# Reordering of the attention loop's transposes, P·V product and key evacuation across TensorE and ScalarE

A Trainium2 kernel in raw Bass, reviewed for correctness before it was run.

## The reference

~~~python
import numpy as np
import jax
import jax.numpy as jnp
def _softmax(x, axis=-1):
    return jax.nn.softmax(x, axis=axis)
def _gelu(x):
    return jax.nn.gelu(x, approximate=True)
def _silu(x):
    return jax.nn.silu(x)
def _sigmoid(x):
    return jax.nn.sigmoid(x)
def _layernorm(x, axis=-1, eps=1e-05):
    m = jnp.mean(x, axis=axis, keepdims=True)
    v = jnp.var(x, axis=axis, keepdims=True)
    return (x - m) / jnp.sqrt(v + eps)
def _scatter_add(tgt, idx, src, axis=0):
    return tgt.at[idx].add(src)
def _segment_sum(src, seg, n):
    return jax.ops.segment_sum(src, seg, n)
kernel_name = 'mk_adaln_d1_jaxref_r8_8ffec9'
def setup_inputs(seed: int=0):
    np.random.seed(seed)
    _w = jnp.asarray
    def _L0_attn_setup():
        import jax, jax.numpy as jnp
        import numpy as np
        B, S, HID = (1, 256, 256)
        H, KVH, HD = (32, 8, 64)
        THETA = 10000.0
        def _rotate_half(x):
            x1, x2 = jnp.split(x, 2, axis=-1)
            return jnp.concatenate([-x2, x1], axis=-1)
        def _rope_cos_sin(seq_len, head_dim, theta, dtype):
            inv_freq = 1.0 / theta ** (jnp.arange(0, head_dim, 2, dtype=jnp.float32) / head_dim)
            pos = jnp.arange(seq_len, dtype=jnp.float32)
            freqs = pos[:, None] * inv_freq[None, :]
            emb = jnp.concatenate([freqs, freqs], axis=-1)
            return (jnp.cos(emb).astype(dtype), jnp.sin(emb).astype(dtype))
        key = jax.random.key(seed)
        k0, k1, k2, k3, k4 = jax.random.split(key, 5)
        w = lambda k, shape: jax.random.normal(k, shape, dtype=jnp.float32) * 0.02
        return {'hidden_states': jax.random.normal(k0, (B, S, HID), dtype=jnp.float32), 'Wq': w(k1, (H * HD, HID)), 'Wk': w(k2, (KVH * HD, HID)), 'Wv': w(k3, (KVH * HD, HID)), 'Wo': w(k4, (HID, H * HD))}
    _L0_attn_in = _L0_attn_setup()
    def _L0_ffn_setup():
        import jax, jax.numpy as jnp
        import numpy as np
        TOP_K = 2
        LORA_SCALE = 32.0 / 16.0
        key = jax.random.key(seed)
        ks = jax.random.split(key, 11)
        B, S, D, F, E, R = (4, 128, 256, 704, 8, 16)
        sd, sf = (1.0 / np.sqrt(D), 1.0 / np.sqrt(F))
        return {'x': jax.random.normal(ks[0], (B, S, D), jnp.float32), 'gate_w': jax.random.normal(ks[1], (E, D), jnp.float32) * 0.02, 'w1': jax.random.normal(ks[2], (F, D), jnp.float32) * sd, 'w3': jax.random.normal(ks[3], (F, D), jnp.float32) * sd, 'w2': jax.random.normal(ks[4], (D, F), jnp.float32) * sf, 'a1': jax.random.normal(ks[5], (E, R, D), jnp.float32) * sd, 'b1': jax.random.normal(ks[6], (E, F, R), jnp.float32) * 0.01, 'a3': jax.random.normal(ks[7], (E, R, D), jnp.float32) * sd, 'b3': jax.random.normal(ks[8], (E, F, R), jnp.float32) * 0.01, 'a2': jax.random.normal(ks[9], (E, R, F), jnp.float32) * sf, 'b2': jax.random.normal(ks[10], (E, D, R), jnp.float32) * 0.01}
    _L0_ffn_in = _L0_ffn_setup()
    _L0_c = _w((lambda *s: np.random.randn(*s).astype(np.float32) * 0.05)(2, 256))
    _L0_wmod = _w((lambda *s: np.random.randn(*s).astype(np.float32) * 0.05)(256, 6 * 256) * 256 ** (-0.5))
    _d = {'L0_attn_hidden_states': _L0_attn_in['hidden_states'], 'L0_attn_Wq': _L0_attn_in['Wq'], 'L0_attn_Wk': _L0_attn_in['Wk'], 'L0_attn_Wv': _L0_attn_in['Wv'], 'L0_attn_Wo': _L0_attn_in['Wo'], 'L0_ffn_gate_w': _L0_ffn_in['gate_w'], 'L0_ffn_w1': _L0_ffn_in['w1'], 'L0_ffn_w3': _L0_ffn_in['w3'], 'L0_ffn_w2': _L0_ffn_in['w2'], 'L0_ffn_a1': _L0_ffn_in['a1'], 'L0_ffn_b1': _L0_ffn_in['b1'], 'L0_ffn_a3': _L0_ffn_in['a3'], 'L0_ffn_b3': _L0_ffn_in['b3'], 'L0_ffn_a2': _L0_ffn_in['a2'], 'L0_ffn_b2': _L0_ffn_in['b2'], 'L0_c': _L0_c, 'L0_wmod': _L0_wmod}
    _x0 = _d['L0_attn_hidden_states']
    _d['L0_attn_hidden_states'] = jax.random.normal(jax.random.fold_in(jax.random.key(seed), 1), (2, 512, 256), dtype=_x0.dtype)
    del _x0
    return _d
def reference(L0_attn_hidden_states, L0_attn_Wq, L0_attn_Wk, L0_attn_Wv, L0_attn_Wo, L0_ffn_gate_w, L0_ffn_w1, L0_ffn_w3, L0_ffn_w2, L0_ffn_a1, L0_ffn_b1, L0_ffn_a3, L0_ffn_b3, L0_ffn_a2, L0_ffn_b2, L0_c, L0_wmod):
    def _L0_attn_ref(hidden_states, Wq, Wk, Wv, Wo):
        import jax, jax.numpy as jnp
        import numpy as np
        B, S, HID = (1, 256, 256)
        H, KVH, HD = (32, 8, 64)
        THETA = 10000.0
        def _rotate_half(x):
            x1, x2 = jnp.split(x, 2, axis=-1)
            return jnp.concatenate([-x2, x1], axis=-1)
        def _rope_cos_sin(seq_len, head_dim, theta, dtype):
            inv_freq = 1.0 / theta ** (jnp.arange(0, head_dim, 2, dtype=jnp.float32) / head_dim)
            pos = jnp.arange(seq_len, dtype=jnp.float32)
            freqs = pos[:, None] * inv_freq[None, :]
            emb = jnp.concatenate([freqs, freqs], axis=-1)
            return (jnp.cos(emb).astype(dtype), jnp.sin(emb).astype(dtype))
        b, s, _ = hidden_states.shape
        dtype = hidden_states.dtype
        q = (hidden_states @ Wq.T).reshape(b, s, H, HD).transpose(0, 2, 1, 3)
        k = (hidden_states @ Wk.T).reshape(b, s, KVH, HD).transpose(0, 2, 1, 3)
        v = (hidden_states @ Wv.T).reshape(b, s, KVH, HD).transpose(0, 2, 1, 3)
        cos, sin = _rope_cos_sin(s, HD, THETA, dtype)
        apply_rope = lambda x: x * cos + _rotate_half(x) * sin
        q = apply_rope(q)
        k = apply_rope(k)
        groups = H // KVH
        k = jnp.repeat(k, groups, axis=1)
        v = jnp.repeat(v, groups, axis=1)
        scale = 1.0 / jnp.sqrt(jnp.asarray(HD, dtype=dtype))
        logits = jnp.einsum('bhqd,bhkd->bhqk', q, k) * scale
        causal = jnp.tril(jnp.ones((s, s), dtype=bool))
        logits = jnp.where(causal, logits, jnp.finfo(dtype).min)
        attn = jax.nn.softmax(logits, axis=-1)
        out = jnp.einsum('bhqk,bhkd->bhqd', attn, v)
        out = out.transpose(0, 2, 1, 3).reshape(b, s, H * HD)
        return out @ Wo.T
    def _L0_ffn_ref(x, gate_w, w1, w3, w2, a1, b1, a3, b3, a2, b2):
        import jax, jax.numpy as jnp
        import numpy as np
        TOP_K = 2
        LORA_SCALE = 32.0 / 16.0
        B, S, D = x.shape
        E = gate_w.shape[0]
        xf = x.reshape(B * S, D)
        N = xf.shape[0]
        logits = xf @ gate_w.T
        top_w, top_i = jax.lax.top_k(logits, TOP_K)
        routing = jax.nn.softmax(top_w, axis=-1)
        w_full = jnp.zeros((N, E), x.dtype).at[jnp.arange(N)[:, None], top_i].add(routing)
        base1 = xf @ w1.T
        base3 = xf @ w3.T
        def expert_step(acc, p):
            A1, B1, A3, B3, A2, B2, we = p
            h1 = base1 + xf @ A1.T @ B1.T * LORA_SCALE
            h3 = base3 + xf @ A3.T @ B3.T * LORA_SCALE
            act = jax.nn.silu(h1) * h3
            out = act @ w2.T + act @ A2.T @ B2.T * LORA_SCALE
            return (acc + we[:, None] * out, None)
        init = jnp.zeros((N, D), x.dtype)
        out, _ = jax.lax.scan(expert_step, init, (a1, b1, a3, b3, a2, b2, w_full.T))
        return out.reshape(B, S, D)
    x = L0_attn_hidden_states
    mod = (_silu(L0_c) @ L0_wmod).reshape(L0_c.shape[0], 6, 1, -1)
    sa, ca, ga, sb, cb, gb = (mod[:, 0], mod[:, 1], mod[:, 2], mod[:, 3], mod[:, 4], mod[:, 5])
    ga = (2 * (ga >= 0) - 1) * jnp.maximum(jnp.abs(ga), 0.25)
    gb = (2 * (gb >= 0) - 1) * jnp.maximum(jnp.abs(gb), 0.25)
    h = _layernorm(x, axis=-1) * (1 + ca) + sa
    x = x + ga * _L0_attn_ref(h, L0_attn_Wq, L0_attn_Wk, L0_attn_Wv, L0_attn_Wo)
    h = _layernorm(x, axis=-1) * (1 + cb) + sb
    x = x + gb * _L0_ffn_ref(h, L0_ffn_gate_w, L0_ffn_w1, L0_ffn_w3, L0_ffn_w2, L0_ffn_a1, L0_ffn_b1, L0_ffn_a3, L0_ffn_b3, L0_ffn_a2, L0_ffn_b2)
    return x
_drawn_inputs = setup_inputs
def setup_inputs(seed=0):
    import zlib
    import numpy as np
    out = dict(_drawn_inputs(seed))
    spreads = {}
    factors = {'L0_attn_Wq': 8.0,
     'L0_attn_Wk': 8.0,
     'L0_attn_Wv': 6.683,
     'L0_attn_Wo': 6.551,
     'L0_ffn_gate_w': 4.434,
     'L0_ffn_a1': 6.479,
     'L0_ffn_b1': 6.477,
     'L0_ffn_a3': 6.693,
     'L0_ffn_b3': 6.772,
     'L0_ffn_a2': 6.681,
     'L0_ffn_b2': 6.727}
    for name, (base, spread) in spreads.items():
        noise = np.random.default_rng([zlib.crc32(name.encode()), seed]).standard_normal(out[name].shape)
        drawn = base * np.exp(spread * noise) if base else spread * noise
        out[name] = jnp.asarray(drawn.astype(out[name].dtype))
    for name, factor in factors.items():
        out[name] = (out[name] * factor).astype(out[name].dtype)
    return out
~~~

## The kernel before

This version passed the check below.

Parts that the change does not touch are left out, as marked.

~~~python
from contextlib import ExitStack
import numpy as np
import concourse.bass as bass
from concourse import mybir
F32 = mybir.dt.float32
F16 = mybir.dt.float16
F32R = mybir.dt.float32r
ALU = mybir.AluOpType
ACT = mybir.ActivationFunctionType
AX = mybir.AxisListType
P = 128
B, S, D = 2, 512, 256
H, KVH, HD = 32, 8, 64
F, E, R = 704, 8, 16
T = S // P
DK = D // P
G = H // KVH
GROUPS = B * KVH
HEADS = B * H
QKV = (G + 2) * HD
ROT = (G + 1) * HD
FT = -(-F // P)
EPS = 1e-5
SHIFT_UNIT = 64.0
SHIFT_BIAS = 4.0 * HD ** 0.5 / SHIFT_UNIT
MASKED = -1.0e30
KEY_OFF = [0, 512, 896, 1152]
PROBS = 1280
LORA_SCALE = 2.0
def wait(eng, sem, value):
    if isinstance(value, int) and value < 1:
        return
    eng.wait_ge(sem, value)
def wait_apart(eng, sem, value, passed):
    wait(eng, sem, value)
    eng.sem_inc(passed, 1)
def block_kernel(nc, x, wqkv, wo, cos, sin, cT, wmod, w1T, w3T, w2T, gateT, a1T, a3T, b1T, b3T, a2T, b2T, out):
    ctx = ExitStack()
    with ctx:
        def sb(name, shape, dt=F32):
            return ctx.enter_context(nc.sbuf_tensor(name, shape, dt))
        def sem(name):
            return ctx.enter_context(nc.semaphore(name))
        ps = ctx.enter_context(nc.psum_tensor("ps", [P, 8, 512], F32))
# ... lines 45 to 73 left out
        def at_sb(name, shape, dt=F32):
            return attention_buffers.enter_context(nc.sbuf_tensor(name, shape, dt))
# ... lines 76 to 145 left out
        s1_done, maxed, m_ready = sem("s1_done"), sem("maxed"), sem("m_ready")
        st_done, exp_done, sel_done, ph_ready, pl_ready = (
            sem(k) for k in ("st_done", "exp_done", "sel_done", "ph_ready", "pl_ready"))
        pv_done, rsum_ready, normed = sem("pv_done"), sem("rsum_ready"), sem("normed")
        ot_done, ot_evac, op_done, op_added = (sem(k) for k in ("ot_done", "ot_evac", "op_done", "op_added"))
# ... lines 151 to 195 left out
        def _(pe):
# ... lines 197 to 215 left out
            def project(g, w, b, t, bank):
# ... lines 217 to 219 left out
                mm.then_inc(proj_done, 1)
            def tk(g, par):
                pe.wait_ge(kh_ready, g + 1)
                pe.wait_ge(kl_ready, g + 1)
# ... lines 224 to 228 left out
            def tq(par, item, ab, done):
                for t in range(T):
                    mm = pe.transpose(ps[:, T_BANK, t * 64:(t + 1) * 64].bitcast(F16), form(par, item, t, ab), ident16[:, :])
                mm.then_inc(done, 1)
            def ta(m, par, item):
                pe.wait_ge(qh_ready, m + 1)
                tq(par, item, 0, ta_done)
# ... lines 236 to 239 left out
            def s1(m, mpar, kpar, f):
                bank = S1_BANK + (mpar + f) % 2
                wait(pe, maxed, 3 * m + f - 1)
                off = 0
                for qt in ([3], [2], [0, 1])[f]:
# ... lines 245 to 248 left out
                mm.then_inc(s1_done, 1)
            def st(n, npar, kpar, f):
                bank = ST_BANK + (npar + f) % 2
                wait(pe, exp_done, 3 * n + f - 1)
                off = 0
                for kt in ([0], [1], [2, 3])[f]:
                    w = S - kt * P
                    for ab in range(2):
                        mm = pe.matmul(ps[:, bank, off:off + w], kT[:, kpar, ab, kt * P:(kt + 1) * P],
                                       qT[:, npar, ab, kt * P:S], start=(ab == 0), stop=(ab == 1))
                    off += w
                mm.then_inc(st_done, 1)
            def pv(n, npar, g, vpar):
                pe.wait_ge(ph_ready, n + 1)
                pe.wait_ge(pl_ready, n + 1)
                pe.wait_ge(v_ready, g + 1)
                wait(pe, normed, n)
                for qt in range(T):
                    at = qt * (HD + 1)
                    for kt in range(qt + 1):
                        c = KEY_OFF[kt] + (qt - kt) * P
                        first, last = kt == 0, kt == qt
                        pe.matmul(ps[:, PV_BANK, at:at + HD + 1], ph[:, npar, c:c + P], vh[:, vpar, kt, :],
                                  start=first, stop=False)
                        pe.matmul(ps[:, PV_BANK, at:at + HD], ph[:, npar, c:c + P], vl[:, vpar, kt, :],
                                  start=False, stop=False)
                        mm = pe.matmul(ps[:, PV_BANK, at:at + HD + 1], pl[:, npar, c:c + P], vh[:, vpar, kt, :],
                                       start=False, stop=last)
                mm.then_inc(pv_done, 1)
            def ot(pair, p, bank):
                pe.wait_ge(normed, 2 * pair + 2)
                for t in range(T):
                    mm = pe.transpose(ps[:, bank, t * P:(t + 1) * P], on[:, p, t, :], ident[:, :])
                mm.then_inc(ot_done, 1)
            def op(gg, g, par, t, bank):
                pe.wait_ge(ot_evac, 2 * gg + 2)
                for p in range(2):
                    mm = pe.matmul(ps[:, bank, 0:D], oT[:, par, p, t * P:(t + 1) * P],
                                   wo_sb[:, 2 * g + p, :], start=(p == 0), stop=(p == 1))
                mm.then_inc(op_done, 1)
            M0, M1 = MISC_BANK, MISC_BANK + 1
            pe.wait_ge(ld_w0, 16)
            for t in range(T):
                if t == 0:
                    pe.wait_ge(hT_ready, 2)
                if t >= 2:
                    pe.wait_ge(rope_done, t - 1)
                project(0, 0, 0, t, MISC_BANK + t % 2)
                if t == 1:
                    transpose_rows(1, 2, xn2, xnT_mm, T)
            pe.wait_ge(ld_mod2, 32)
            pe.wait_ge(mod_sb, 1)
            modulation(range(4, 12))
            pe.wait_ge(hT_ready, 2 * B)
            for t in range(T - 1):
                pe.wait_ge(rope_done, t + 3)
                project(1, 0, 1, t, MISC_BANK + t % 2)
            tk(0, 0)
            pe.wait_ge(tk_evac, 1)
            ta(0, 0, 0)
            pe.wait_ge(ta_evac, 1)
            for f in range(3):
                s1(0, 0, 0, f)
            ta(1, 0, 1)
            pe.wait_ge(g_wide, 2)
            for i in range(4 * B):
                kind, b, k = i // 4, (i // 2) % 2, i % 2
                wd = (gwide if kind == 0 else gwide2)[:, 2 * b + k, :]
                mm = pe.transpose(ps[:, 2 + i // 4, (i % 4) * P:(i % 4 + 1) * P], wd, ident[:, :])
            mm.then_inc(g_mm, 1)
            pe.wait_ge(ta_evac, 2)
            tb(0, 0, 0)
            pe.wait_ge(g_ready, 2)
            pe.wait_ge(ld_w, 16 * (KVH - 1))
            pe.wait_ge(ld_wo, 16)
            def group(g, b, known=None):
                gg, par = 2 * g + b, b
                before = known if known is not None else 2
                after = GROUPS - 1 - known if known is not None else 2
                for j in range(G):
                    n, jp = 4 * gg + j, j % 2
                    more1, more2 = after > 0 or j < 3, after > 0 or j < 2
                    par1, item1 = (par, j + 1) if j < 3 else (1 - par, 0)
                    par2, item2 = (par, j + 2) if j < 2 else (1 - par, j - 2)
                    pe.wait_ge(tb_evac, n + 1)
                    if more1:
                        pe.wait_ge(ta_evac, n + 2)
                        if j == 3:
                            pe.wait_ge(tk_evac, gg + 2)
                    for f in range(3):
                        if f == 2:
                            if j == 2 and after:
                                tk(gg + 1, 1 - par)
                            elif more2:
                                ta(n + 2, par2, item2)
                        if more1:
                            s1(n + 1, 1 - jp, par1, f)
                        st(n, jp, par, f)
                    if j == 0 and before > 1:
                        if after > 0:
                            pe.wait_ge(rope_done, 4 * gg + 7)
                        op(gg - 2, g - 1, par, 2, M1)
                    if j == 1 and before > 1:
                        pe.wait_ge(op_added, 4 * gg - 5)
                        op(gg - 2, g - 1, par, 3, M1)
                    if j == 2 and before > 0:
                        if after > 0:
                            pe.wait_ge(rope_done, 4 * gg + (9 if after > 1 else 8))
                        op(gg - 1, g + b - 1, 1 - par, 0, M0)
                    if j == 3 and before > 0:
                        pe.wait_ge(op_added, 4 * gg - 3)
                        op(gg - 1, g + b - 1, 1 - par, 1 if after else 2, M0)
                    if j > 1 and after == 0:
                        if j == 3:
                            pe.wait_ge(op_added, 4 * gg - 2)
                        op(gg - 1, g + b - 1, 1 - par, 2 * j - 3, M1)
                    if j == 2 and after:
                        pv(n - 1, 1 - jp, gg, par)
                        pe.wait_ge(tk_evac, gg + 2)
                        ta(n + 2, par2, item2)
                    elif more1:
                        if more2:
                            pe.wait_ge(ta_evac, n + 3)
                        tb(n + 1, par1, item1)
                    if j == 0 and after > 0:
                        if before > 0:
                            pe.wait_ge(ot_evac, 2 * gg - 1)
                        else:
                            pe.wait_ge(rope_done, 4 * gg + 7)
                        project(gg + 1, g + b, 1 - b, 3, M0)
                    if j > 0 and after > 1:
                        if j == 1:
                            pe.wait_ge(rope_done, 4 * gg + 8)
                        elif j == 2:
                            if before > 0:
                                pe.wait_ge(ot_evac, 2 * gg)
                        else:
                            pe.wait_ge(rope_done, 4 * gg + 10)
                        project(gg + 2, g + 1, b, j - 1, M0 if j == 1 else M1)
                    if j == 2 and after:
                        pe.wait_ge(ta_evac, n + 3)
                        tb(n + 1, par1, item1)
                    if j == 1 and before > 0:
                        if before > 1:
                            pe.wait_ge(op_added, 4 * gg - 4)
                        else:
                            pe.wait_ge(rope_done, 4 * gg + 7)
                        ot(2 * gg - 1, 1, M1)
                    if j == 3:
                        if before > 0:
                            pe.wait_ge(op_added, 4 * gg - 2 if after else 4 * gg - 1)
                        else:
                            pe.wait_ge(rope_done, 4 * gg + 9)
                        ot(2 * gg, 0, M0)
                    if (before > 0 or j > 0) and not (j == 2 and after):
                        gp, vpar = (gg, par) if j > 0 else (gg - 1, 1 - par)
                        pv(n - 1, 1 - jp, gp, vpar)
            group(0, 0, 0)
            group(0, 1, 1)
            with pe.Fori(1, KVH - 1) as g:
                group(g, 0)
                group(g, 1)
            group(KVH - 1, 0, GROUPS - 2)
            group(KVH - 1, 1, GROUPS - 1)
            L = GROUPS - 1
            pv(HEADS - 1, 1, L, 1)
            pe.wait_ge(ot_evac, 2 * L + 1)
            ot(2 * L + 1, 1, M0)
            for t in range(T):
                pe.wait_ge(op_added, 4 * L - 1 + t)
                op(L, KVH - 1, 1, t, MISC_BANK + t % 2)
            pe.wait_ge(maxed, 3 * HEADS)
            transpose_rows(0, 0, xn_f[:, 0], xnT_mm, B * T)
            def mm3(o, lh, ll, rh, rl, first, last):
                pe.matmul(o, lh, rh, start=first, stop=False)
                pe.matmul(o, lh, rl, start=False, stop=False)
                return pe.matmul(o, ll, rh, start=False, stop=last)
            def gate_logits(b):
                pe.wait_ge(fs["h2"], 2 * (b + 1))
                if b == 0:
                    pe.wait_ge(tb_evac, HEADS)
                else:
                    pe.wait_ge(fs["h2h"], 2 * B)
                for t in range(T):
                    for k in range(DK):
                        mm = pe.matmul(ps[:, 4 + 2 * b, t * E:(t + 1) * E], hT[:, b, k, t * P:(t + 1) * P], gate_sb[:, k, :],
                                       start=(k == 0), stop=(k == DK - 1))
                mm.then_inc(fs["gate_mm"], 1)
            def mask_transposes(b, which):
                for i in which:
                    if i < 2:
                        pe.wait_ge(fs["wide"], 2 * b + i + 1)
                    else:
                        pe.wait_ge(fs[("dwide", "w1", "w2")[i - 2]], b + 1)
                    if i == 0 and b == 0:
                        pe.wait_ge(normed, HEADS)
                    elif i == 1:
                        pe.wait_ge(fs["lg"], b + 1)
                    elif i == 2:
                        pe.wait_ge(fs["mT"], 5 * b + 1)
                    elif i > 2:
                        pe.wait_ge(fs["tm"], 4 * b + i)
                    bank = 4 + 2 * b + ((i + 1) % 2 if i < 3 else i - 3)
                    for t in range(T):
                        mm = pe.transpose(ps[:, bank, t * P:(t + 1) * P], wide[:, i, t, :], ident[:, :])
                    mm.then_inc(fs["mT_mm"], 1)
            def lora_inputs(b):
                pe.wait_ge(fs["h2l"], 2 * (b + 1))
                pe.wait_ge(fs["wl_p"], 3)
                for c in range(2):
                    pe.wait_ge(fs["mT"], 5 * b + 2 + c)
                    for k in range(DK):
                        mm = mm3(ps[:, 4 + 2 * b + c, :], a13_h[:, c, k, :], a13_l[:, c, k, :], hT_h[:, b, k, :], hT_l[:, b, k, :],
                                 k == 0, k == DK - 1)
                    mm.then_inc(fs["t_mm"], 1)
            def h_base(b, f):
                m, i = min(P, F - f * P), b * FT + f
                bank = 2 * (i % 2)
                if i == 0:
                    pe.wait_ge(fs["wl_v"], 1)
                    pe.wait_ge(fs["wl_p"], 1)
                    pe.wait_ge(fs["h2h"], 2)
                elif i == 1:
                    pe.wait_ge(exp_done, 3 * HEADS)
                else:
                    pe.wait_ge(fs["p"], 2 * i - 2)
                if f < 2:
                    pe.wait_ge(fs["h2l"], 2 * (b + 1))
                fc = slice(f * P, f * P + m)
                for c in range(2):
                    for k in range(DK):
                        mm3(ps[0:m, bank + c, :], w13_h[:, c, k, fc], w13_l[:, c, k, fc], hT_h[:, b, k, :], hT_l[:, b, k, :],
# ... lines 481 to 520 left out
            for b in range(B):
                for f in range(FT):
                    if f < FT - 1:
                        if b > 0 or f > 0:
                            h_base(b, f + 1)
                        h_lora(b, f + 1)
                        if b == 0 and f == 1:
                            gate_logits(1)
                    elif b == 0:
                        h_base(1, 0)
                        h_lora(1, 0)
                    h_second(b, f)
                    if f > 0:
                        z_product(b, f - 1, 1)
                    z_product(b, f, 0)
                    if b == 0:
                        if f == 0:
                            pe.wait_ge(op_added, 4 * GROUPS)
                            transpose_rows(1, 6, xn_f[:, 1], xnT_mm, (B + 1) * T)
                        if f == 2:
                            mask_transposes(1, (0, 1, 2))
                        if f == 3:
                            lora_inputs(1)
                        if f == 4:
                            mask_transposes(1, (3, 4))
                z_product(b, FT - 1, 1)
                pe.wait_ge(fs["g"], FT * (b + 1))
                if b == 0:
                    pe.wait_ge(fs["mT"], 5 * B)
                else:
                    pe.wait_ge(fs["og"], 2)
                for i in range(2):
                    for t in range(2 * i, 2 * i + 2):
                        at = (t % 2) * D
                        for f in range(FT):
                            m = min(P, F - f * P)
                            pe.matmul(ps[:, 6 + i, at:at + D], gsum[0:m, f, t * P:(t + 1) * P], w2_sb[0:m, f, :],
                                      start=(f == 0), stop=False)
                        if t == 0:
                            pe.wait_ge(fs["u"], b + 1)
                        mm = pe.matmul(ps[:, 6 + i, at:at + D], uT[:, 1, t * P:(t + 1) * P], b2_sb[:, :],
                                       start=False, stop=True)
                    mm.then_inc(fs["o_mm"], 1)
        @block.scalar
        def _(act):
            act.dma_start(c_sb[:, :, :], cT).then_inc(ld_c, 16)
            xv = x.rearrange("b (t p) d -> p (b t) d", p=P)
            act.dma_start(xs[:, T:2 * T, :], xv[:, T:2 * T, :]).then_inc(ld_x1, 16)
            act.dma_start(wq_sb[:, 0, :, :], wqkv[0]).then_inc(ld_w0, 16)
            act.wait_ge(ld_c, 16)
            act.activation(c_e[:, :, :], c_sb[:, :, :], ACT.Exp, scale=-1.0).then_inc(c_exp, 1)
            def root(b, k):
                act.wait_ge(ln_eps, k)
                act.activation(sd[:, b * T:(b + 1) * T], ve[:, b * T:(b + 1) * T], ACT.Sqrt).then_inc(ln_sqrt, 1)
            def modulate(b, bank0, add, done, base):
                for k in range(DK):
                    act.wait_ge(xnT_mm, base + 2 * b + k + 1)
                    act.activation(hT[:, b, k, :], ps[:, bank0 + k, :], ACT.Identity, bias=modT[:, add + k, b:b + 1],
                                   scale=modT[:, add + 2 + k, b:b + 1]).then_inc(done, 1)
            for b in range(B):
                root(b, b + 1)
                act.wait_ge(mod_add, 1)
                modulate(b, 2 * b, 0, hT_ready, 0)
            def k_high(g, par):
                act.wait_ge(rotk_ready, g + 1)
                act.activation(src[:, par, G, :, :, 0:HD],
                               rot[:, :, G, :].unsqueeze(2).broadcast_to([P, T, 2, HD]), ACT.Copy).then_inc(kh_ready, 1)
            def q_high(m, par, item, g):
                act.wait_ge(rotq_ready, 2 * g + 1 + item // 2)
                act.activation(src[:, par, item, :, 0, :].rearrange("p t (c d) -> p t c d", c=2),
                               rot[:, :, item, :].unsqueeze(2).broadcast_to([P, T, 2, HD]), ACT.Copy).then_inc(qh_ready, 1)
            def v_high(g, par):
                act.wait_ge(rope_done, 4 * g + 4)
                wait(act, pv_done, 4 * g - 4)
                act.activation(vh[:, par, :, 0:HD], ra[:, par, :, ROT:QKV], ACT.Copy).then_inc(vh_ready, 1)
            def tk_out(g, par):
                act.wait_ge(tk_done, g + 1)
                act.activation(kT[:, par, :, :].rearrange("p a s -> p (a s)"), ps[:, T_BANK, :].bitcast(F16), ACT.Copy)\
                   .then_inc(tk_evac, 1)
            def ta_out(m, mpar):
                act.wait_ge(ta_done, m + 1)
                act.activation(qT[:, mpar, 0, :], ps[:, T_BANK, 0:256].bitcast(F16), ACT.Copy).then_inc(ta_evac, 1)
            def exps(n, npar):
                wait(act, pl_ready, n - 1)
                for f in range(3):
                    act.wait_ge(st_done, 3 * n + f + 1)
                    w, off = (512, 384, 384)[f], (0, 512, 896)[f]
                    act.activation(prob[:, npar, off:off + w], ps[:, ST_BANK + (npar + f) % 2, 0:w], ACT.Exp,
                                   scale=HD ** -0.5).then_inc(exp_done, 1)
            def p_high(n, npar):
                act.wait_ge(sel_done, n + 1)
                wait(act, pv_done, n - 1)
                act.activation(ph[:, npar, :], prob[:, npar, :], ACT.Copy).then_inc(ph_ready, 1)
            def w13_high(c):
                if c == 0:
                    act.wait_ge(ld_ffn, 16 * 12)
                    act.wait_ge(proj_done, 4 * GROUPS)
                    act.wait_ge(rotk_ready, GROUPS)
                    act.wait_ge(rotq_ready, 2 * GROUPS)
                    act.wait_ge(v_ready, GROUPS)
                    act.wait_ge(kl_ready, GROUPS)
                    act.wait_ge(ql_ready, HEADS)
                    act.wait_ge(qh_ready, HEADS)
                    act.wait_ge(vh_ready, GROUPS)
                act.activation(w13_h[:, c, :, :], w13_sb[:, c, :, :], ACT.Copy).then_inc(fs["wh"], 1)
            def ot_out(pair, par, p, bank):
                act.wait_ge(ot_done, pair + 1)
                act.activation(oT[:, par, p, :], ps[:, bank, :], ACT.Copy).then_inc(ot_evac, 1)
            act.wait_ge(s_const, 1)
            k_high(0, 0)
            q_high(0, 0, 0, 0)
            tk_out(0, 0)
            q_high(1, 0, 1, 0)
            ta_out(0, 0)
            act.wait_ge(mod_mm, 2)
            for i in range(2):
                act.wait_ge(g_m, i + 1)
                act.activation((gwide, gwide2)[i].rearrange("p (b k) d -> p b k d", b=B),
                               g_abs[:, 2 * i:2 * i + 2, :].rearrange("p k b -> p b k").unsqueeze(3).broadcast_to([P, B, 2, P]),
                               ACT.Copy).then_inc(g_wide, 1)
            ta_out(1, 1)
            q_high(2, 0, 2, 0)
            act.wait_ge(g_mm, 1)
            for i in range(2):
                act.activation(gates[:, 2 * i:2 * i + 2, :].rearrange("p a d -> p (a d)"), ps[:, 2 + i, :],
                               ACT.Copy).then_inc(g_ready, 1)
            def group(g, b, known=None):
                gg, par = 2 * g + b, b
                before = known if known is not None else 2
                after = GROUPS - 1 - known if known is not None else 2
                for j in range(G):
                    n, jp = 4 * gg + j, j % 2
                    exps(n, jp)
                    if j == 2 and after > 0:
                        tk_out(gg + 1, 1 - par)
                    if after > 0 or j < 2:
                        ta_out(n + 2, jp)
                    if j == 1 and after > 0:
                        k_high(gg + 1, 1 - par)
                    if j == 0:
                        v_high(gg, par)
                    p_high(n, jp)
                    if j == 0:
                        q_high(n + 3, par, 3, gg)
                    elif after > 0:
                        q_high(n + 3, 1 - par, j - 1, gg + 1)
                    if j == 1 and before > 0:
                        ot_out(2 * gg - 1, 1 - par, 1, MISC_BANK + 1)
                    if j == 3:
                        ot_out(2 * gg, par, 0, MISC_BANK)
                    if j > 1 and after == 0:
                        w13_high(j - 2)
            group(0, 0, 0)
            group(0, 1, 1)
            with act.Fori(1, KVH - 1) as g:
                group(g, 0)
                group(g, 1)
            group(KVH - 1, 0, GROUPS - 2)
            group(KVH - 1, 1, GROUPS - 1)
            act.activation(b13_h[:, :, :], b13_sb[:, :, :], ACT.Copy).then_inc(fs["wh"], 1)
            act.activation(a13_h[:, :, :, :], a13_sb[:, :, :, :], ACT.Copy).then_inc(fs["wh"], 1)
            def modulate_ffn(b, bank0):
                modulate(b, bank0, 6, fs["h2"], 2 * B)
                for k in range(DK):
                    act.activation(hT_h[:, b, k, :], ps[:, bank0 + k, :], ACT.Identity, bias=modT[:, 6 + k, b:b + 1],
                                   scale=modT[:, 8 + k, b:b + 1]).then_inc(fs["h2h"], 1)
            def tm_high(b):
                for i in range(4):
                    act.wait_ge(fs["tm"], 4 * b + i + 1)
                    act.activation(tm_h[:, b, i, :], tm[:, i, :], ACT.Copy).then_inc(fs["tmh"], 1)
            def masks_out(b, which):
                for i in which:
                    act.wait_ge(fs["mT_mm"], 5 * b + i + 1)
                    bank = 4 + 2 * b + ((i + 1) % 2 if i < 3 else i - 3)
                    act.activation(maskT[b][:, i, :], ps[:, bank, :], ACT.Copy).then_inc(fs["mT"], 1)
            def weights_wide(b):
                act.wait_ge(fs["dv"], b + 1)
                act.activation(fs1[:, 4, :], fs1[:, 3, :], ACT.Exp).then_inc(fs["ex"], 1)
                if b > 0:
                    act.wait_ge(fs["mT_mm"], 5)
                for i, name in enumerate(("w1", "w2")):
                    act.wait_ge(fs["den"], 3 * b + 2 + i)
                    act.activation(wide[:, 3 + i, :, :], fs1[:, 6 + i, :].unsqueeze(2).broadcast_to([P, T, P]), ACT.Copy)\
                       .then_inc(fs[name], 1)
            root(0, B + 1)
            ot_out(2 * GROUPS - 1, 1, 1, MISC_BANK)
            act.wait_ge(proj_done, 4 * GROUPS)
            act.wait_ge(tb_done, HEADS)
            modulate_ffn(0, 0)
            weights_wide(0)
            act.wait_ge(fs["wl_v"], 1)
            act.wait_ge(fs["wl_p"], 1)
            masks_out(0, (0, 1, 2))
            root(1, B + 2)
            tm_high(0)
            masks_out(0, (3, 4))
            for b in range(B):
                for f in range(FT):
                    m = min(P, F - f * P)
                    i = b * FT + f
                    bank = 2 * (i % 2)
                    for s in range(2):
                        act.wait_ge(fs["h_mm"] if s == 0 else fs["d_mm"], 2 * i + 1)
                        wait(act, fs["p"], 2 * i + s - 1)
                        act.activation(sil[0:m, s, :], ps[0:m, bank, :], ACT.Silu).then_inc(fs["silu"], 1)
                        if b == 0 and f == 1 and s == 0:
                            modulate_ffn(1, 6)
                    if b == 0:
                        if f == 2:
                            weights_wide(1)
                            masks_out(1, (0, 1, 2))
                        if f == 3:
                            tm_high(1)
# ... lines 734 to 736 left out
        def _(dve):
# ... lines 738 to 785 left out
            def rope(g, par, t, bank):
                wait(dve, v_ready, g - 1)
                wait(dve, rotk_ready, g - 1)
                wait(dve, rotq_ready, 2 * g - 2)
                dve.wait_ge(proj_done, 4 * g + t + 1)
                dve.tensor_tensor(ra[:, par, t, :], ps[:, bank, 0:QKV], cos_sb[:, t, :], ALU.mult)
# ... lines 792 to 803 left out
            def rotate_key(g, par):
                wait(dve, kh_ready, g)
                wait(dve, kl_ready, g)
                dve.wait_ge(rope_done, 4 * g + 4)
                rotate(par, slice(G, G + 1), rotk_ready)
            def rotate_queries(g, par, half):
                wait(dve, qh_ready, 4 * g - 2 + 2 * half)
                wait(dve, ql_ready, 4 * g - 2 + 2 * half)
                dve.wait_ge(rope_done, 4 * g + 4)
                rotate(par, slice(2 * half, 2 * half + 2), rotq_ready)
# ... lines 814 to 830 left out
            def norm(n, pair, p, half):
# ... lines 832 to 834 left out
                dve.wait_ge(rsum_ready, n + 1)
                wait(dve, ot_done, pair - 1)
                dve.tensor_tensor(on[:, p, :, half * HD:(half + 1) * HD], o[:, :, 0:HD],
                                  rsum[:, :].unsqueeze(2).broadcast_to([P, T, HD]), ALU.mult).then_inc(normed, 1)
# ... lines 839 to 872 left out
            def group(g, b, known=None):
                gg, par = 2 * g + b, b
                before = known if known is not None else 2
                after = GROUPS - 1 - known if known is not None else 2
                for j in range(G):
                    n, jp = 4 * gg + j, j % 2
                    more1, more2 = after > 0 or j < 3, after > 0 or j < 2
                    par1, item1 = (par, j + 1) if j < 3 else (1 - par, 0)
                    par2, item2 = (par, j + 2) if j < 2 else (1 - par, j - 2)
                    if more1:
                        row_max(n + 1, 1 - jp, par1, item1)
                    if before > 0 or j > 1:
                        norm(n - 2, 2 * gg - 1 + j // 2, 1 - j // 2, jp)
                    if more1 and not (j == 2 and after > 0):
                        tb_out(n + 1, 1 - jp)
                    if j < 2 and before > 1:
                        op_add(gg - 2, b, j + 2, M1)
                    if j > 1 and before > 0:
                        op_add(gg - 1, 1 - b, j - 2 if after else 2 * j - 4, M0)
                    if j > 1 and after == 0:
# ... lines 893 to 897 left out
                    if j == 2 and after > 0:
                        tb_out(n + 1, 1 - jp)
                    if j == 0 and after > 0:
                        rope(gg + 1, 1 - par, 3, M0)
# ... lines 902 to 911 left out
            L = GROUPS - 1
# ... lines 913 to 998 left out
            def activation_product(b, f, s):
# ... lines 1000 to 1004 left out
                dve.wait_ge(fs["p"], q + 1)
                wait(dve, fs["z_mm"], q - 1)
                if i > 0:
                    dve.wait_ge(fs["g"], i)
# ... lines 1009 to 1044 left out
        def _(pool):
# ... lines 1046 to 1074 left out
            def q_low(m, par, item):
                pool.wait_ge(qh_ready, m + 1)
                pool.tensor_tensor(src[:, par, item, :, 1, 0:HD], rot[:, :, item, :], src[:, par, item, :, 0, 0:HD],
                                   ALU.subtract).then_inc(ql_ready, 1)
            def causal_zero(n, npar):
                for off, step, need in ((0, 512, 2), (896, 256, 3)):
                    wait_apart(pool, exp_done, 3 * n + need, pool_passed)
                    if step == 512:
                        v = prob[:, npar, 0:1024].rearrange("p (a c) -> p a c", a=2)[:, :, 0:P]
                    else:
                        v = prob[:, npar, 896:1280].rearrange("p (a c) -> p a c", a=3)[:, 0:3:2, :]
                    ins = pool.affine_select(out=v, in_=v, compare_op=ALU.is_ge, fill=0.0, base=0,
                                             pattern=[[0, 2], [1, P]], channel_multiplier=-1)
                ins.then_inc(sel_done, 1)
            def p_low(n, npar):
                pool.wait_ge(ph_ready, n + 1)
                wait(pool, pv_done, n - 1)
                pool.tensor_tensor(pl[:, npar, :], prob[:, npar, :], ph[:, npar, :], ALU.subtract).then_inc(pl_ready, 1)
            k_low(0, 0)
            q_low(0, 0, 0)
            q_low(1, 0, 1)
            def group(g, b, known=None):
                gg, par = 2 * g + b, b
                after = GROUPS - 1 - known if known is not None else 2
                for j in range(G):
                    n, jp = 4 * gg + j, j % 2
                    par2, item2 = (par, j + 2) if j < 2 else (1 - par, j - 2)
                    causal_zero(n, jp)
                    if j < 2 or after > 0:
                        q_low(n + 2, par2, item2)
                    if j == 0:
                        v_low(gg, par)
                    if j == 1 and after > 0:
                        k_low(gg + 1, 1 - par)
                    p_low(n, jp)
            group(0, 0, 0)
            group(0, 1, 1)
# ... lines 1112 to 1145 left out
def kernel(L0_attn_hidden_states, L0_attn_Wq, L0_attn_Wk, L0_attn_Wv, L0_attn_Wo, L0_ffn_gate_w, L0_ffn_w1,
# ... lines 1147 to 1163 left out
    cos = np.concatenate([np.tile(np.concatenate([c1, c1], 1), (1, G + 1)), np.ones((S, HD), np.float32)], 1)
# ... lines 1165 to 1176 left out
    args = [nc.dram_tensor(k, a.shape, mybir.dt.from_np(a.dtype), kind="ExternalInput").ap() for k, a in arrays.items()]
    args.append(nc.dram_tensor("out", (B, S, D), F32, kind="ExternalOutput").ap())
# ... lines 1179 to 1182 left out
~~~

## The change

The change re-times one step of the software-pipelined attention loop. On TensorE, the high-half query transpose now follows the three score fills instead of sitting before the last one. In the step that prepares the next group's keys, the P·V product moves to the end of the step like in every other step. On ScalarE, the key-transpose evacuation is placed between the second and third exponentials, so the shared transpose bank frees sooner and TensorE can start the next query transpose with less waiting.

~~~diff
--- before.py
+++ after.py
@@ -335,16 +335,15 @@
                         pe.wait_ge(ta_evac, n + 2)
                         if j == 3:
                             pe.wait_ge(tk_evac, gg + 2)
                     for f in range(3):
-                        if f == 2:
-                            if j == 2 and after:
-                                tk(gg + 1, 1 - par)
-                            elif more2:
-                                ta(n + 2, par2, item2)
+                        if f == 2 and j == 2 and after:
+                            tk(gg + 1, 1 - par)
                         if more1:
                             s1(n + 1, 1 - jp, par1, f)
                         st(n, jp, par, f)
+                    if j != 2 and more2:
+                        ta(n + 2, par2, item2)
                     if j == 0 and before > 1:
                         if after > 0:
                             pe.wait_ge(rope_done, 4 * gg + 7)
                         op(gg - 2, g - 1, par, 2, M1)
@@ -362,9 +361,8 @@
                         if j == 3:
                             pe.wait_ge(op_added, 4 * gg - 2)
                         op(gg - 1, g + b - 1, 1 - par, 2 * j - 3, M1)
                     if j == 2 and after:
-                        pv(n - 1, 1 - jp, gg, par)
                         pe.wait_ge(tk_evac, gg + 2)
                         ta(n + 2, par2, item2)
                     elif more1:
                         if more2:
@@ -399,9 +397,9 @@
                             pe.wait_ge(op_added, 4 * gg - 2 if after else 4 * gg - 1)
                         else:
                             pe.wait_ge(rope_done, 4 * gg + 9)
                         ot(2 * gg, 0, M0)
-                    if (before > 0 or j > 0) and not (j == 2 and after):
+                    if before > 0 or j > 0:
                         gp, vpar = (gg, par) if j > 0 else (gg - 1, 1 - par)
                         pv(n - 1, 1 - jp, gp, vpar)
             group(0, 0, 0)
             group(0, 1, 1)
@@ -599,11 +597,12 @@
                    .then_inc(tk_evac, 1)
             def ta_out(m, mpar):
                 act.wait_ge(ta_done, m + 1)
                 act.activation(qT[:, mpar, 0, :], ps[:, T_BANK, 0:256].bitcast(F16), ACT.Copy).then_inc(ta_evac, 1)
-            def exps(n, npar):
-                wait(act, pl_ready, n - 1)
-                for f in range(3):
+            def exps(n, npar, fills):
+                if 0 in fills:
+                    wait(act, pl_ready, n - 1)
+                for f in fills:
                     act.wait_ge(st_done, 3 * n + f + 1)
                     w, off = (512, 384, 384)[f], (0, 512, 896)[f]
                     act.activation(prob[:, npar, off:off + w], ps[:, ST_BANK + (npar + f) % 2, 0:w], ACT.Exp,
                                    scale=HD ** -0.5).then_inc(exp_done, 1)
@@ -649,11 +648,12 @@
                 before = known if known is not None else 2
                 after = GROUPS - 1 - known if known is not None else 2
                 for j in range(G):
                     n, jp = 4 * gg + j, j % 2
-                    exps(n, jp)
+                    exps(n, jp, (0, 1))
                     if j == 2 and after > 0:
                         tk_out(gg + 1, 1 - par)
+                    exps(n, jp, (2,))
                     if after > 0 or j < 2:
                         ta_out(n + 2, jp)
                     if j == 1 and after > 0:
                         k_high(gg + 1, 1 - par)
~~~

## The check

The check is the build for the chip, then a run in the instruction-level simulator with its race detector on. The run must end, and the outputs must be finite and agree with the reference within bounds. The ways it can end:

A. it passes
B. a data race: two accesses to the same memory (SBUF, PSUM or DRAM) that nothing orders, a PSUM bank conflict among them
C. a semaphore race: a wait that different increments can meet, or an increment or clear that is not ordered with a wait and can change what the wait sees
D. deadlock or hang: instructions wait on each other for ever, whether the build finds the cycle, the simulator stops, or the run times out
E. NaN or inf turns up in an output or on the way
F. wrong values: finite, but they differ from the reference by more than the check allows
G. a read of memory that was never written or still holds another tile's data, or an access out of bounds
H. the build refuses the kernel: no space, an operand or instruction that the hardware rules do not allow, or a check of the builder such as low-precision accumulation
I. the chip stops the program with an error

## The review, before the run

Notation: step n = 4·gg + j. Semaphore counts are those after the named operation.

**Transpose bank `T_BANK` (most shared resource).** Writers are `tk`, `ta` and `tb` on PE. Readers are `tk_out` and `ta_out` on ACT and `tb_out` on DVE.
- For j ≠ 2, the step opens with `pe.wait_ge(tb_evac, n + 1)`, so tb(n) is drained. Then `ta(n + 2)` runs after the fills, then `pe.wait_ge(ta_evac, n + 3)`, then `tb(n + 1)`.
- For j = 2 with `after`, the order is tk, `pe.wait_ge(tk_evac, gg + 2)`, ta, `ta_evac` n+3, tb.
- The writer sequence is unchanged and every overwrite still has its wait.

**`qT[:, jp, 0]`.** `ta_out(n + 2, jp)` overwrites what st(n) reads. It still follows `exps(n, jp, (2,))`, which waits `st_done` 3n+3. For j ≠ 2 the transpose itself is now also behind st(n, 2) in PE order. This is at least as safe as before.

**`kT[:, 1 - par]`.** The earlier `tk_out` overwrites keys last read by st(4gg−1). That precedes tk in PE order, and ACT has already waited `st_done` 3n+2. At j = 2, s1(n+1) and st(n) use `par`. The first reader of the new keys, at j = 3, waits `tk_evac` gg+2.

**Deadlock, the place deserving least trust.** ACT now blocks on `tk_done` gg+2 before exp(n, 2).
- In PE order, only fills 0 and 1 of step n come before tk. st(n, 1) needs `exp_done` 3n, and s1(n+1, 1) needs `maxed` 3n+3, both from the previous step's work.
- tk needs `kh_ready` and `kl_ready` gg+2. These come from `k_high` and `k_low` at j = 1, and neither needs exp(4gg+2, 2).
- After tk, st(n, 2) needs `exp_done` 3n+1, which ACT gives before `tk_out`. No cycle.

**Moved P·V at j = 2.** pv(n−1) now follows the `tk_evac`, `ot_evac` and `ta_evac` waits and tb(n+1).
- `tk_evac` needs tk and, ahead of `tk_out` on ACT, exp(n, 0) and exp(n, 1). `ot_evac` 2gg comes from ACT at j = 1. `ta_evac` n+3 needs exp(n, 2) and ta. tb needs row_max(n+1) and `q_low`. None of these needs pv(4gg+1).
- Consumers of pv(4gg+1) are norm(4gg+1) on DVE, `p_high(4gg+3)` with `wait(act, pv_done, n - 1)`, and `p_low(4gg+3)`. All belong to j = 3.
- pv(n−1) itself waits `normed` n−1, given by norm(4gg), which DVE runs at j = 2 before it waits in `tb_out`.
- It is issued exactly once per step: the mid-step call and the `not (j == 2 and after)` exclusion go together. At j = 2, `gp, vpar` give `gg, par`, as in the old call.

**Ordering formerly implied by pv's waits.** Between its old and new places lie ta, `project` into M1 and tb.
- For M1 with `before > 0`, `ot_evac` 2gg covers the previous transpose.
- At gg = 0 there is no wait there, but PE took `rope_done` 7 at j = 0, past the 6 that rope(1, 1) needs.
- Nothing leaned on `ph_ready`, `pl_ready` or `normed`.

**Score banks and `prob`.** The exponentials keep their order, so `exp_done` counts and the st waits 3n−1, 3n and 3n+1 still name the right bank. `wait(act, pl_ready, n - 1)` stays in front of fill 0. Pool waits for 3n+2 and 3n+3 are met as before.

**Edge groups.**
- `after == 0`: old ta ran at j = 0, 1, and `j != 2 and more2` gives the same. pv was already at the end.
- gg = 0, j = 0: no pv in either version.
- `after == 1`: tk, ta and tb remain and there is no projection at j = 2.

**Build and numerics.** The only `exps` call in the ScalarE block has been split to the new signature. Shapes, dtypes, accumulation flags and arithmetic are untouched. The PV group stays contiguous in its own bank.

Chances: A 93%, B 2%, C 1%, D 2%, E 0.5%, F 0.5%, G 0.5%, H 0.3%, I 0.2%.

Forecast: A

## The result

The version passed the check.

## An earlier try

An earlier version of this change failed with a data race:

~~~text
RaceCondition: Single-core race (core 0)
WRITE(qT) without proper synchronization with prior op READ(qT) which is PE instruction #101, but this WRITE is only synchronized with PE instructions through #96.
Prior Instruction I-232 :  PE Matmult out=[dt.float32@ps_set+1280:[[4096, 128], [1, 128]]] in=[dt.float16@qT_set+384:[[2048, 128], [1, 128]], dt.float16@kT_set+384:[[2048, 128], [1, 128]]] start_tensor_calc=True stop_tensor_calc=False tile_size=(128, 128) tile_position=(0, 0) 
Current Instruction I-2898 : ACT Activation wait:S[ta_done]>=3 out=[dt.float16@qT_set:[[2048, 128], [1, 512]]] in=[dt.float16@ps_set+4096:[[8192, 128], [1, 512]], 0, 1, 0] func=ActivationFunctionType.Copy  update:S[ta_evac]++1
~~~

From that version to this one:

~~~diff
--- before.py
+++ after.py
@@ -330,26 +330,25 @@
                     more1, more2 = after > 0 or j < 3, after > 0 or j < 2
                     par1, item1 = (par, j + 1) if j < 3 else (1 - par, 0)
                     par2, item2 = (par, j + 2) if j < 2 else (1 - par, j - 2)
                     pe.wait_ge(tb_evac, n + 1)
                     if more1:
                         pe.wait_ge(ta_evac, n + 2)
                         if j == 3:
                             pe.wait_ge(tk_evac, gg + 2)
                     for f in range(3):
-                        if f == 2:
-                            if j == 2 and after:
-                                tk(gg + 1, 1 - par)
-                            elif more2:
-                                ta(n + 2, par2, item2)
+                        if f == 2 and j == 2 and after:
+                            tk(gg + 1, 1 - par)
                         if more1:
                             s1(n + 1, 1 - jp, par1, f)
                         st(n, jp, par, f)
+                    if j != 2 and more2:
+                        ta(n + 2, par2, item2)
                     if j == 0 and before > 1:
                         if after > 0:
                             pe.wait_ge(rope_done, 4 * gg + 7)
                         op(gg - 2, g - 1, par, 2, M1)
                     if j == 1 and before > 1:
                         pe.wait_ge(op_added, 4 * gg - 5)
                         op(gg - 2, g - 1, par, 3, M1)
                     if j == 2 and before > 0:
                         if after > 0:
@@ -647,22 +646,20 @@
             def group(g, b, known=None):
                 gg, par = 2 * g + b, b
                 before = known if known is not None else 2
                 after = GROUPS - 1 - known if known is not None else 2
                 for j in range(G):
                     n, jp = 4 * gg + j, j % 2
                     exps(n, jp, (0, 1))
                     if j == 2 and after > 0:
                         tk_out(gg + 1, 1 - par)
-                    elif j < 2 or after > 0:
-                        ta_out(n + 2, jp)
                     exps(n, jp, (2,))
-                    if j == 2 and after > 0:
+                    if after > 0 or j < 2:
                         ta_out(n + 2, jp)
                     if j == 1 and after > 0:
                         k_high(gg + 1, 1 - par)
                     if j == 0:
                         v_high(gg, par)
                     p_high(n, jp)
                     if j == 0:
                         q_high(n + 3, par, 3, gg)
                     elif after > 0:
~~~

## Which parts matter

Each of these was run through the same check:

- the change without its part at lines 339 to 343 (from `if f == 2:`) of the kernel before: failed with a data race ("PsumBankConflict: PSUM bank conflict (core 0): Activation READ(ps) and the earlier PE WRITE(ps) both use PSUM bank 4, partitions 0-31, and nothing orders them: the earlier instruction is PE instruction #106 and engine Activation is only synchronized with PE instructions through #102. Two engines may not access one 2048-byte PSUM bank within the same 32-partition quadrant at the same time, reads included and whether or not their bytes overlap (here partitions 0-127 on PE and 0-127 on Activation): the bank is one single-ported RAM per partition and the har")
- the change without its part at lines 347 to 347 (from `if j == 0 and before > 1:`) of the kernel before: deadlocked ("DeadlockException: Deadlock detected! / simulate(): machine quiescent with 21 timeline(s) still parked — deadlock: /   core 0 I-231: parked on SemWait { wait: SyncWait { sync_type: semaphore, id: 148, ant_name: Some("ta_evac"), wait_mode: sem_ge_imm, wait_value: Some(3), wait_reg: None }, receive_overhead_ns: 12 }")

## Why

The change keeps every writer behind the reads it must follow. The earlier try and the two partial runs test the places around `ta` and `ta_out`.

**Query half in `qT`.** `ta_out(n + 2, jp)` rewrites `qT[:, mpar, 0, :]`, which the third fill of `st(n)` reads.
- On ScalarE, `ta_out` now stands after `exps(n, jp, (2,))`. That call waits `act.wait_ge(st_done, 3 * n + f + 1)` with f = 2, so all score matmuls of step n are done.
- On TensorE, `if j != 2 and more2:` puts `ta` after the loop over f, so its `ta_done` also follows those matmuls.

The earlier try had neither: `ta` stood before the third fill and `ta_out` between the second and third exponentials. It failed on that write, with `wait:S[ta_done]>=3`, which is `ta_out(2, 0)` at n = 0.

The read it collided with fits `st(0)`, third fill. Output offset 1280 is 2·512 + 256, and `off` is 256 once kt = 2 is done. `start_tensor_calc=True` means ab = 0. That makes it the third of the fill's four matmuls, so if it is #101 the fill ends at #102.

The kernel before passed with `ta` in its old place and `ta_out` after all three exponentials. The ScalarE order alone is therefore enough there. Whether the TensorE move alone would have been enough was not run.

**One `ta` per step.** The transpose is removed at f = 2 and added after the fills; the two edits belong together.
- With the removal left out, j = 0 issues `ta(2)` twice. The first raises `ta_done` to 3, and nothing then orders ScalarE's read of `T_BANK` with the second's writes. The report says bank 4, with ScalarE ordered through #102 and the write at #106. Four transposes after #102 is the second `ta`. The Trainium skill's page "PSUM — Partial Sum Buffer" says two engines on one bank and quadrant collide, reads included.
- With the addition left out, `ta(2)` is never issued. In code order, TensorE at j = 0 finishes its fills and reaches `pe.wait_ge(ta_evac, n + 3)` with n = 0, so it waits for 3, as the report prints. By the code, ScalarE finishes `exps(0)` and then waits in `ta_out(2, 0)` for `ta_done` 3. The prologue gave only two, and no instruction ahead of TensorE's wait supplies the third.

**Transpose bank.** The writers keep their order. `pe.wait_ge(tb_evac, n + 1)` opens each step. Then come `ta` and `pe.wait_ge(ta_evac, n + 3)` before `tb`. At j = 2, `pe.wait_ge(tk_evac, gg + 2)` stands between `tk` and `ta`.

**Earlier `tk_out`.** ScalarE now waits for `tk_done` before its third exponential. TensorE issues `tk` before that step's third fills. `st(n, 2)` needs `exp_done` 3n + 1, which the first exponential of step n supplies before `tk_out`. There is no cycle. Had `tk` moved behind `st(n, 2)`, the `exp_done` wait in that fill would still not depend on the third exponential (not run).

**Moved P·V product.** The mid-step `pv` and the exclusion `not (j == 2 and after)` go together, so each product is issued once. What must follow it first comes a step later, in step 4gg + 3: `norm`, which uses the product, and `p_high` and `p_low`, which overwrite its inputs `ph` and `pl`. Dropping only one half would repeat or lose a product (not run).

The evidence does not isolate the `tk_out` move or the P·V move. Both appear only inside versions with the other edits; their safety rests on the code and on the full pass. No timing is shown.

## On a chip

The pass leaves open whether the new order saves time on a chip, since no run above gives a duration. It also leaves open the outputs on a chip: nothing shown compares the outputs on hardware.

## The review in hindsight

The forecast was right. The step that decided it was the `qT` check: "It still follows `exps(n, jp, (2,))`, which waits `st_done` 3n+3." The earlier try failed exactly where that order was missing, and the removal run reports ScalarE ordered through #102, which covers the #101 read of the earlier try.

The review also checked that `ta` keeps its place among the writers of the transpose bank and is issued in the same steps as before ("`j != 2 and more2` gives the same", said of the last group). The two partial runs show what a duplicate or a missing issue does.

The review put its least trust in the earlier `tk_out`. No run above tests that place alone. Its argument there, that `st(n, 2)` needs `exp_done` 3n + 1, follows from the printed `wait(pe, exp_done, 3 * n + f - 1)`.

## What to carry to other kernels

When a copy out of PSUM is moved earlier, check its destination as well as its source. A semaphore on the producing transpose says nothing about matmuls issued after it that still read the old destination, as the earlier try showed.

When an instruction moves within a loop body, treat the removal and the insertion as one edit and count its semaphore per trip. An extra issue satisfied a wait too early and gave a bank conflict; a missing one left a wait on `ta_evac` parked.
